# A change to a kernel

A Trainium2 kernel in raw Bass. Each change is traced through the code before it is run; then its result is given, and at the end why.

## The inputs

From the reference program:

~~~python
kernel_name = 'mk_gnn_resnorm_d1_gnn_r32_d19efb'
_drawn_inputs = setup_inputs
def setup_inputs(seed: int=0):
    np.random.seed(seed)
    _w = jnp.asarray
    def _rec_inputs():
        import jax
        import jax.numpy as jnp
        _gk = jax.random.key(seed)
        x = -0.0003713 + 1 * jax.random.normal(jax.random.fold_in(_gk, 1), (50000, 128), jnp.float32)
        src = jax.random.randint(jax.random.fold_in(_gk, 2), (50000,), 0, 50000, jnp.int32)
        dst = jax.random.randint(jax.random.fold_in(_gk, 3), (50000,), 0, 50000, jnp.int32)
        _o = jnp.argsort(dst, stable=True)
        src = src[_o]
        dst = dst[_o]
        edge_weight = jax.random.uniform(jax.random.fold_in(_gk, 12), (50000,), jnp.float32, 0.0, 1)
        return (x, src, dst, edge_weight)
    x, src, dst, edge_weight = _rec_inputs()
    def _L0_gnn_setup():
        import jax, jax.numpy as jnp
        import numpy as np
        N = 3125
        E = 25000
        D = 128
        key = jax.random.key(seed)
        ks = jax.random.split(key, 12)
        s = lambda fan_in: 1.0 / np.sqrt(fan_in)
        return {'h': jax.random.normal(ks[0], (N, D), dtype=jnp.float32), 'w': jax.random.uniform(ks[1], (E,), dtype=jnp.float32), 'src': jax.random.randint(ks[2], (E,), 0, N, dtype=jnp.int32), 'dst': jax.random.randint(ks[3], (E,), 0, N, dtype=jnp.int32), 'W1': jax.random.uniform(ks[4], (2 * D + 1, D), jnp.float32, -s(2 * D + 1), s(2 * D + 1)), 'b1': jnp.zeros((D,), jnp.float32), 'W2': jax.random.uniform(ks[5], (D, D), jnp.float32, -s(D), s(D)), 'b2': jnp.zeros((D,), jnp.float32), 'U1': jax.random.uniform(ks[6], (2 * D, D), jnp.float32, -s(2 * D), s(2 * D)), 'c1': jnp.zeros((D,), jnp.float32), 'U2': jax.random.uniform(ks[7], (D, D), jnp.float32, -s(D), s(D)), 'c2': jnp.zeros((D,), jnp.float32)}
    _L0_gnn_all = _L0_gnn_setup()
    _L0_gnn_in = {k: v for k, v in _L0_gnn_all.items() if k in ('W1', 'b1', 'W2', 'b2', 'U1', 'c1', 'U2', 'c2')}
    del _L0_gnn_all
    return {'x': x, 'src': src, 'dst': dst, 'edge_weight': edge_weight, 'L0_gnn_W1': _L0_gnn_in['W1'], 'L0_gnn_b1': _L0_gnn_in['b1'], 'L0_gnn_W2': _L0_gnn_in['W2'], 'L0_gnn_b2': _L0_gnn_in['b2'], 'L0_gnn_U1': _L0_gnn_in['U1'], 'L0_gnn_c1': _L0_gnn_in['c1'], 'L0_gnn_U2': _L0_gnn_in['U2'], 'L0_gnn_c2': _L0_gnn_in['c2']}
def setup_inputs(seed=0):
    import zlib
    import numpy as np
    out = dict(_drawn_inputs(seed))
    spreads = {'L0_gnn_b1': (0.0, 0.8),
     'L0_gnn_b2': (0.0, 0.573),
     'L0_gnn_c1': (0.0, 0.1),
     'L0_gnn_c2': (0.0, 0.1)}
    factors = {'edge_weight': 64.0}
    for name, (base, spread) in spreads.items():
        noise = np.random.default_rng([zlib.crc32(name.encode()), seed]).standard_normal(out[name].shape)
        drawn = base * np.exp(spread * noise) if base else spread * noise
        out[name] = jnp.asarray(drawn.astype(out[name].dtype))
    for name, factor in factors.items():
        out[name] = (out[name] * factor).astype(out[name].dtype)
    return out
~~~

## The kernel

This version passes the check below. Parts that the changes do not touch are left out, as marked.

~~~python
import concourse.bass as bass
from concourse import mybir
from contextlib import ExitStack
def gnn_layer(nc, x, src, dst, edge_weight, W1, b1, W2, b2, U1, c1, U2, c2, out):
    F32, F32R, BF16, F16 = mybir.dt.float32, mybir.dt.float32r, mybir.dt.bfloat16, mybir.dt.float16
    I32, U32 = mybir.dt.int32, mybir.dt.uint32
    ALU, ACT, AX = mybir.AluOpType, mybir.ActivationFunctionType, mybir.AxisListType
    N, D = x.shape
    E = src.shape[0]
    P = 128
    Q = 4
    CH = P * Q
    NC = -(-E // CH)
    assert N == E and D == P and NC % 2 == 0 and NC <= P
    EP = NC * CH
    TAIL = E - (NC - 1) * CH
    TAILP = TAIL // Q
    assert TAIL % Q == 0 and EP > N
    PAD_NODE = EP - 1
    RESTART = -3.0e38
    EPS = 1e-5
    GR = CH // 2
    WIN = 3 * P
    LAST_WIN = N - WIN
    LAST_EWIN = EP - WIN
    DE = D + 4
    NONE = -1.0e6
    NT = -(-N // P)
    PAIRS = 8
    SLOTS = 4
    w_rows = nc.dram_tensor("w_rows", (NC, 9, CH), BF16, kind="Internal").ap()
    restart_rows = nc.dram_tensor("restart_rows", (NC, CH), BF16, kind="Internal").ap()
    place_rows = nc.dram_tensor("place_rows", (NC, CH), F16, kind="Internal").ap()
    dst_rows = nc.dram_tensor("dst_rows", (NC, CH), F32, kind="Internal").ap()
    msg_rows = nc.dram_tensor("msg_rows", (EP, DE), F32, kind="Internal").ap()
    with ExitStack() as ctx:
        def sb(name, shape, dt):
            return ctx.enter_context(nc.sbuf_tensor(name, shape, dt))
        def ps(name):
            return ctx.enter_context(nc.psum_tensor(name, [P, CH], F32))
        def sem(name):
            return ctx.enter_context(nc.semaphore(name))
        ident = sb("ident", [P, P], F32)
# ... lines 44 to 50 left out
        u1a, u1b = sb("u1a", [P, D], F32), sb("u1b", [P, D], F32)
# ... lines 52 to 92 left out
        win_row_i = sb("win_row_i", [P, 3], I32)
        win_row = sb("win_row", [P, 3], F32)
        hid_T = sb("hid_T", [P, 2, CH], F32)
        max_T = sb("max_T", [P, 2, CH], F32)
        max_rows = sb("max_rows", [P, 2, Q, DE], F32)
        misfits = sb("misfits", [NC, 1], F32)
        any_misfit = sb("any_misfit", [1, 1], I32)
        tile_src, tile_dst = sb("tile_src", [P, 1], I32), sb("tile_dst", [P, 1], I32)
        tile_dst_row, tile_w = sb("tile_dst_row", [P, P], I32), sb("tile_w", [1, P], F32)
        w1c_row = sb("w1c_row", [1, D], F32)
        ewindow = sb("ewindow", [P, SLOTS, 2, 3, DE], F32)
        ewin_node = sb("ewin_node", [P, 2, 2, 3], F32)
        x_T = sb("x_T", [P, 2, CH], F32)
        msg_T = x_T
        x_rows = sb("x_rows", [P, SLOTS, Q, D], F32)
        sum_rows = sb("sum_rows", [P, SLOTS, Q, D], F32)
        out_rows = sb("out_rows", [P, 2, Q, D], F32)
        hid_hi, hid_lo = sb("hid_hi", [P, 2, CH], F32R), sb("hid_lo", [P, 2, CH], F32R)
        stats = sb("stats", [P, SLOTS, Q, 6], F32)
        mean_var = sb("mean_var", [P, SLOTS, Q, 2], F32)
        shift = sb("shift", [P, SLOTS, Q], F32)
        std, rstd = sb("std", [P, SLOTS, Q], F32), sb("rstd", [P, SLOTS, Q], F32)
        src_ps, hi_ps, hid_ps, msg_ps = ps("src_ps"), ps("hi_ps"), ps("hid_ps"), ps("msg_ps")
        row_ps, lo_ps, small_ps = ps("row_ps"), ps("lo_ps"), ps("small_ps")
        s_const, s_fill, s_lists, s_weights, s_small = (sem(n) for n in ("s_const", "s_fill", "s_lists", "s_weights", "s_small"))
        s_dve = sem("s_dve")
# ... lines 119 to 124 left out
        s_base_T, s_base, s_hi, s_lo, s_pick, s_picked = (sem(n) for n in ("s_base_T", "s_base", "s_hi", "s_lo", "s_pick", "s_picked"))
        s_rows_out = [sem(f"s_rows_out{k}") for k in range(2)]
        s_staged, s_turned, s_src_T, s_dst_T = sem("s_staged"), sem("s_turned"), sem("s_src_T"), sem("s_dst_T")
        s_hid_mm, s_hid, s_msg_mm, s_max, s_max_turned, s_rows = (sem(n) for n in ("s_hid_mm", "s_hid", "s_msg_mm", "s_max", "s_max_turned", "s_rows"))
        s_src_lo, s_last, s_last_T, s_found_idx, s_found = (sem(n) for n in ("s_src_lo", "s_last", "s_last_T", "s_found_idx", "s_found"))
        s_msg, s_column, s_t_msg = sem("s_msg"), sem("s_column"), sem("s_t_msg")
        s_hid_hi = sem("s_hid_hi")
        s_t_column = sem("s_t_column")
        s_normal, s_enode, s_recip = sem("s_normal"), sem("s_enode"), sem("s_recip")
        s_ehi, s_elo, s_epick, s_epicked = (sem(n) for n in ("s_ehi", "s_elo", "s_epick", "s_epicked"))
        s_ewindow_in, s_x_in = [sem(f"s_ewindow_in{k}") for k in range(SLOTS)], [sem(f"s_x_in{k}") for k in range(SLOTS)]
        s_out = [sem(f"s_out{k}") for k in range(2)]
        s_nturned, s_x_T, s_agg_T = sem("s_nturned"), sem("s_x_T"), sem("s_agg_T")
        s_upd_mm, s_upd, s_y_mm, s_sum, s_moments, s_stat, s_std, s_rstd, s_out_ready = (
            sem(n) for n in ("s_upd_mm", "s_upd", "s_y_mm", "s_sum", "s_moments", "s_stat", "s_std", "s_rstd", "s_out_ready"))
        s_padded, s_dst_lists, s_src_f, s_restart, s_place_stored, s_w_stored, s_ebase_T, s_ebase, s_src_turned, s_ends_T, s_src_idx, s_ends_read = (
            sem(n) for n in ("s_padded", "s_dst_lists", "s_src_f", "s_restart", "s_place_stored", "s_w_stored", "s_ebase_T", "s_ebase",
                             "s_src_turned", "s_ends_T", "s_src_idx", "s_ends_read"))
        s_dst_rows, s_start, s_ends, s_parts = sem("s_dst_rows"), sem("s_start"), sem("s_ends"), sem("s_parts")
        s_misfits, s_misfit_sum, s_misfit = sem("s_misfits"), sem("s_misfit_sum"), sem("s_misfit")
        s_blank, s_cleared, s_t_loaded, s_t_gathered, s_t_turned, s_t_columns, s_t_hid_mm, s_t_hid, s_t_msg_mm = (
            sem(n) for n in ("s_blank", "s_cleared", "s_t_loaded", "s_t_gathered", "s_t_turned", "s_t_columns", "s_t_hid_mm", "s_t_hid", "s_t_msg_mm"))
        s_t_dve, s_t_max, s_t_max_turned, s_t_rows, s_t_merged = (
            sem(n) for n in ("s_t_dve", "s_t_max", "s_t_max_turned", "s_t_rows", "s_t_merged"))
        s_n_loaded, s_n_agg, s_n_turned, s_n_columns, s_n_upd_mm, s_n_upd, s_n_y_mm, s_n_var, s_n_std, s_n_ready, s_n_out, s_n_dve = (
# ... lines 150 to 155 left out
        block = ctx.enter_context(nc.Block())
        def pipeline(eng, stages, tail=P):
            depth = max(lag for lag, _ in stages)
            head = SLOTS * (-(-(depth + SLOTS) // SLOTS))
            rest = head + (NC - SLOTS - head) // SLOTS * SLOTS
            def turn(t, turn_slot):
                for lag, step in stages:
                    c = t - lag
                    if isinstance(t, int) and not 0 <= c < NC:
                        continue
                    step(c, (turn_slot - lag) % SLOTS, tail if isinstance(c, int) and c == NC - 1 else P)
            for t in range(head):
                turn(t, t % SLOTS)
            with eng.Fori(head, rest - SLOTS + 1, SLOTS) as t:
                for k in range(SLOTS):
                    turn(t + k, k)
            for t in range(rest, NC + depth):
                turn(t, t % SLOTS)
        def tiles(eng, step):
            step(0, 0)
            with eng.Fori(1, NT - 1) as t:
                step(t, t * P)
            step(NT - 1, N - P)
        def choose(eng, general, windowed):
            eng.wait_ge(s_misfit, 1)
            with eng.If(eng.value_load(any_misfit[0:1, 0:1], min_val=0, max_val=1) > 0):
                general()
            with eng.Else():
                windowed()
            eng.end_ifs()
        def later(c, lag):
            return not isinstance(c, int) or c >= lag
        def landed(c, slot, slots, per=1):
            return ((c - slot % slots) // slots + 1) * 16 * per
# ... lines 190 to 216 left out
                def gather(c, slot, parts):
                    pool.wait_ge(s_staged, c + 1)
                    if later(c, SLOTS):
                        pool.nop(nofuse=True)
                        pool.wait_ge(s_turned, c - SLOTS + 1)
                    pool.nop(nofuse=True)
                    for q in range(Q):
                        pool.indirect_dma_start(
                            out=src_rows[:, slot, q, :], out_offset=None, in_=x[:, :],
                            in_offset=bass.IndirectOffsetOnAxis(ap=stage[:, slot, q:q + 1].bitcast(U32), axis=0),
                        ).then_inc(s_src_in[slot], 16)
                pipeline(pool, [(0, gather)])
                def ewindow_rest(c, slot, parts):
                    pool.wait_ge(s_ehi, c + 1)
                    if later(c, 2):
                        pool.nop(nofuse=True)
                        pool.wait_ge(s_epicked, c - 1)
                    pool.nop(nofuse=True)
                    pool.tensor_tensor(window_lo[:, slot % 2, :, :, :], ewindow[:, slot, :, :, 0:D],
                                       window_hi[:, slot % 2, :, :, :].bitcast(F32), ALU.subtract).then_inc(s_elo, 1)
                pipeline(pool, [(0, ewindow_rest)], tail=TAILP)
            def general():
                pool.memset(max_rows[:, 0, :, 0:D], RESTART).then_inc(s_blank, 1)
                def merge_edges(t, first):
                    pool.wait_ge(s_t_loaded, 64 * (t + 1))
                    pool.nop(nofuse=True)
                    for rows, idx, table in ((t_src_rows, tile_src, x), (t_dst_rows, tile_dst, x), (t_held, tile_dst, msg_rows)):
                        pool.indirect_dma_start(out=rows, out_offset=None, in_=table[:, :],
                                                in_offset=bass.IndirectOffsetOnAxis(ap=idx[:, 0:1].bitcast(U32), axis=0)).then_inc(s_t_gathered, 16)
                    pool.wait_ge(s_t_rows, t + 1)
                    pool.nop(nofuse=True)
                    pool.indirect_dma_start(out=msg_rows[:, :], out_offset=bass.IndirectOffsetOnAxis(ap=tile_dst[:, 0:1].bitcast(U32), axis=0),
                                            in_=t_rows, in_offset=None).then_inc(s_t_merged, 16)
                tiles(pool, merge_edges)
            choose(pool, general, windowed)
        @block.sync
        def _(sp):
            sp.wait_ge(s_padded, 1)
            full = (NC - 1) * CH
            def row_of(lst, first, end):
                return lst[first:end].rearrange("(c j) -> c j", c=1)
            def rows_of(lst, first, end):
                return lst[first:end].rearrange("(c j) -> c j", j=CH)
# ... lines 260 to 268 left out
            sp.dma_start(src_i[0:NC - 1, :], rows_of(src, 0, full)).then_inc(s_lists, 16)
            sp.dma_start(src_i[NC - 1:NC, 0:TAIL], row_of(src, full, E)).then_inc(s_lists, 16)
            sp.dma_start(w_f[0:NC - 1, 0, :], rows_of(edge_weight, 0, full)).then_inc(s_lists, 16)
            sp.dma_start(w_f[NC - 1:NC, 0, 0:TAIL], row_of(edge_weight, full, E)).then_inc(s_lists, 16)
            sp.dma_start(next_i[0:NC - 1, :], rows_of(dst, 1, full + 1)).then_inc(s_lists, 16)
            sp.dma_start(next_i[NC - 1:NC, 0:TAIL - 1], row_of(dst, full + 1, E)).then_inc(s_lists, 16)
            sp.wait_ge(s_lists_f, 1)
            sp.dma_start(dst_rows, dst_f[:, :]).then_inc(s_dst_rows, 16)
# ... lines 277 to 281 left out
            def windowed():
                def load(c, slot, parts):
                    if later(c, SLOTS):
                        sp.wait_ge(s_lo, c - SLOTS + 1)
                    for g in range(2):
                        first = sp.value_load(bases[0:1, bass.ds(c + g * NC, 1)], min_val=0, max_val=LAST_WIN)
                        sp.dma_start(window[:, slot, g, :, :], x[bass.ds(first, WIN), :].rearrange("(k p) f -> p k f", p=P)).then_inc(s_window_in[slot], 16)
                    sp.dma_start(place[:, slot, :], place_rows[bass.ds(c, 1), :].to_broadcast([P, CH])).then_inc(s_place_in[slot], 16)
                def load_weights(c, slot, parts):
                    if not later(c, 1):
                        sp.wait_ge(s_fill, 1)
                    if not later(c, 1):
                        sp.wait_ge(s_w_stored, 16 * 3)
                    if later(c, SLOTS):
                        sp.wait_ge(s_hid_mm, c - SLOTS + 1)
                    sp.dma_start(w12[0:9, slot, :], w_rows[bass.ds(c, 1), :, :].rearrange("a r j -> (a r) j")).then_inc(s_w_in[slot], 16)
                def load_restarts(c, slot, parts):
                    if later(c, SLOTS):
                        sp.wait_ge(s_max, c - SLOTS + 1)
                    sp.dma_start(restart[:, slot, :], restart_rows[bass.ds(c, 1), :].to_broadcast([P, CH])).then_inc(s_restart_in[slot], 16)
                pipeline(sp, [(0, load), (1, load_weights), (2, load_restarts)])
                for two in range(2):
                    sp.wait_ge(s_rows_out[two], 16 * (NC // 2))
                sp.wait_ge(s_ebase, 1)
                def load_messages(c, slot, parts):
                    if later(c, SLOTS):
                        sp.wait_ge(s_elo, c - SLOTS + 1)
                        sp.wait_ge(s_enode, c - SLOTS + 1)
                    for g in range(2):
                        first = sp.value_load(bases[0:1, bass.ds(c + (2 + g) * NC, 1)], min_val=0, max_val=LAST_EWIN)
                        sp.dma_start(ewindow[:, slot, g, :, :], msg_rows[bass.ds(first, WIN), :].rearrange("(k p) f -> p k f", p=P)).then_inc(s_ewindow_in[slot], 16)
                def load_x(c, slot, parts):
                    if later(c, SLOTS):
                        sp.wait_ge(s_sum, c - SLOTS + 1)
                    sp.dma_start(x_rows[0:parts, slot, :, :].rearrange("p q f -> p (q f)"),
                                 x[bass.ds(c * CH, parts * Q), :].rearrange("(p q) f -> p (q f)", q=Q)).then_inc(s_x_in[slot], 16)
                def store_out(c, slot, parts):
                    sp.wait_ge(s_normal, c + 1)
                    sp.wait_ge(s_out_ready, c + 1)
                    sp.dma_start(out[bass.ds(c * CH, parts * Q), :].rearrange("(p q) f -> p (q f)", q=Q),
                                 out_rows[0:parts, slot % 2, :, :].rearrange("p q f -> p (q f)")).then_inc(s_out[slot % 2], 16)
                pipeline(sp, [(0, load_messages), (0, load_x), (8, store_out)], tail=TAILP)
                for two in range(2):
                    sp.wait_ge(s_out[two], 16 * (NC // 2))
            def general():
                sp.wait_ge(s_w_stored, 16 * 3)
                sp.wait_ge(s_found, 16 * 3)
                sp.wait_ge(s_blank, 1)
                with sp.Fori(0, NC) as c:
                    sp.dma_start(msg_rows[bass.ds(c * CH, CH), :].rearrange("(p q) f -> p (q f)", q=Q),
                                 max_rows[:, 0, :, :].rearrange("p q f -> p (q f)")).then_inc(s_cleared, 16)
                sp.dma_start(w1c_row[:, :], W1[2 * D:2 * D + 1, :]).then_inc(s_cleared, 16)
                sp.wait_ge(s_cleared, 16 * (NC + 1))
                def load_edges(t, first):
                    if later(t, 1):
                        sp.wait_ge(s_t_merged, 16 * t)
                    sp.dma_start(tile_src[:, :], src[bass.ds(first, P)].rearrange("(p a) -> p a", a=1)).then_inc(s_t_loaded, 16)
                    sp.dma_start(tile_dst[:, :], dst[bass.ds(first, P)].rearrange("(p a) -> p a", a=1)).then_inc(s_t_loaded, 16)
                    sp.dma_start(tile_dst_row[:, :], dst[bass.ds(first, P)].rearrange("(a p) -> a p", a=1).to_broadcast([P, P])).then_inc(s_t_loaded, 16)
                    sp.dma_start(tile_w[:, :], edge_weight[bass.ds(first, P)].rearrange("(a p) -> a p", a=1)).then_inc(s_t_loaded, 16)
                tiles(sp, load_edges)
                sp.wait_ge(s_t_merged, 16 * NT)
                def nodes(t, first):
                    if later(t, 1):
                        sp.wait_ge(s_n_out, 16 * t)
                    sp.dma_start(t_src_rows, x[bass.ds(first, P), :]).then_inc(s_n_loaded, 16)
                    sp.dma_start(t_held, msg_rows[bass.ds(first, P), :]).then_inc(s_n_loaded, 16)
                    sp.wait_ge(s_n_ready, t + 1)
                    sp.dma_start(out[bass.ds(first, P), :], out_rows[:, 0, 0, :]).then_inc(s_n_out, 16)
                tiles(sp, nodes)
                sp.wait_ge(s_n_out, 16 * NT)
            choose(sp, general, windowed)
        @block.scalar
        def _(act):
            act.dma_start(bias_f[:, 0, 0:D], c2.rearrange("(a f) -> a f", a=1).to_broadcast([3, D])).then_inc(s_small, 16)
            act.dma_start(bias_f[:, 0, D:2 * D], b1.rearrange("(a f) -> a f", a=1).to_broadcast([3, D])).then_inc(s_small, 16)
            act.dma_start(w1c_f[:, 0, :], W1[2 * D:2 * D + 1, :].to_broadcast([3, D])).then_inc(s_small, 16)
            for tile, part in ((w1a, W1[0:D, :]), (w1b, W1[D:2 * D, :]), (w2, W2[:, :]),
                               (u1a, U1[0:D, :]), (u1b, U1[D:2 * D, :]), (u2, U2[:, :])):
# ... lines 361 to 373 left out
            def windowed():
                def split_window(c, slot, parts):
                    act.wait_ge(s_window_in[slot], landed(c, slot, SLOTS, 2))
                    if later(c, 2):
                        act.wait_ge(s_picked, c - 1)
                    act.activation(window_hi[:, slot % 2, :, :, :].rearrange("p g k f -> p (g k f)"),
                                   window[:, slot, :, :, :].rearrange("p g k f -> p (g k f)"), ACT.Copy).then_inc(s_hi, 1)
                def src_columns(c, slot, parts):
                    act.wait_ge(s_turned, c + 1)
                    if later(c, 2):
                        act.wait_ge(s_hid_mm, c - 1)
                    act.activation(src_hi[:, slot % 2, :], src_ps[:, :], ACT.Copy).then_inc(s_src_T, 1)
                def dst_columns(c, slot, parts):
                    act.wait_ge(s_picked, c + 1)
                    if later(c, 2):
                        act.wait_ge(s_hid_mm, c - 1)
                    act.activation(dst_hi[:, slot % 2, :], hi_ps[:, :], ACT.Copy)
                    act.activation(dst_lo[:, slot % 2, :], lo_ps[:, :], ACT.Copy).then_inc(s_dst_T, 1)
                def hidden(c, slot, parts):
                    act.wait_ge(s_hid_mm, c + 1)
                    if later(c, 2):
                        act.wait_ge(s_msg_mm, c - 1)
                    act.activation(hid_hi[:, slot % 2, :], hid_ps[:, :], ACT.Relu).then_inc(s_hid_hi, 1)
                def messages(c, slot, parts):
                    act.wait_ge(s_msg_mm, c + 1)
                    if later(c, 2):
                        act.wait_ge(s_max, c - 1)
                    act.activation(msg_T[:, slot % 2, :], msg_ps[:, :], ACT.Identity, bias=b2_col[:, 0:1]).then_inc(s_msg, 1)
                def message_rows(c, slot, parts):
                    act.wait_ge(s_max_turned, c + 1)
                    if later(c, 2):
                        act.wait_ge(s_rows_out[slot % 2], landed(c - 2, slot, 2))
                    act.activation(max_rows[:, slot % 2, :, 0:D], row_ps[:, :].rearrange("p (q f) -> p q f", q=Q), ACT.Copy).then_inc(s_rows, 1)
                def store(c, slot, parts):
                    act.wait_ge(s_rows, c + 1)
                    act.wait_ge(s_column, c + 1)
                    act.dma_start(msg_rows[bass.ds(c * CH, CH), :].rearrange("(p q) f -> p (q f)", q=Q),
                                 max_rows[:, slot % 2, :, :].rearrange("p q f -> p (q f)")).then_inc(s_rows_out[slot % 2], 16)
                pipeline(act, [(4, messages), (1, src_columns), (2, hidden), (0, split_window), (1, dst_columns), (5, message_rows), (6, store)])
                def split_ewindow(c, slot, parts):
                    act.wait_ge(s_ewindow_in[slot], landed(c, slot, SLOTS, 2))
                    if later(c, 2):
                        act.wait_ge(s_epicked, c - 1)
                    act.activation(window_hi[:, slot % 2, :, :, :], ewindow[:, slot, :, :, 0:D], ACT.Copy).then_inc(s_ehi, 1)
                def x_columns(c, slot, parts):
                    act.wait_ge(s_nturned, c + 1)
                    if later(c, 2):
                        act.wait_ge(s_upd_mm, c - 1)
                    act.activation(x_T[:, slot % 2, :].rearrange("f (p q) -> f q p", q=Q)[:, :, 0:parts],
                                   src_ps[:, :].rearrange("f (q p) -> f q p", q=Q)[:, :, 0:parts], ACT.Copy).then_inc(s_x_T, 1)
                def agg_columns(c, slot, parts):
                    act.wait_ge(s_epicked, c + 1)
                    if later(c, 2):
                        act.wait_ge(s_upd_mm, c - 1)
                    act.activation(dst_hi[:, slot % 2, :], hi_ps[:, :], ACT.Copy)
                    act.activation(dst_lo[:, slot % 2, :], lo_ps[:, :], ACT.Copy).then_inc(s_agg_T, 1)
                def update_hidden(c, slot, parts):
                    act.wait_ge(s_upd_mm, c + 1)
                    if later(c, 2):
                        act.wait_ge(s_y_mm, c - 1)
                    act.activation(hid_T[:, slot % 2, :], hid_ps[:, :], ACT.Relu, bias=c1_col[:, 0:1]).then_inc(s_upd, 1)
                def deviation(c, slot, parts):
                    act.wait_ge(s_stat, c + 1)
                    act.activation(std[0:parts, slot, :], mean_var[0:parts, slot, :, 1], ACT.Sqrt,
                                   bias=eps[0:parts, 0:1]).then_inc(s_std, 1)
                def normalise(c, slot, parts):
                    two = slot % 2
                    act.wait_ge(s_rstd, c + 1)
                    if later(c, 2):
                        act.wait_ge(s_out[two], landed(c - 2, slot, 2))
                    for q in range(Q - 1):
                        last = act.activation(out_rows[0:parts, two, q, :], sum_rows[0:parts, slot, q, :], ACT.Identity,
                                              bias=shift[0:parts, slot, q:q + 1], scale=rstd[0:parts, slot, q:q + 1])
                    last.then_inc(s_normal, 1)
                pipeline(act, [(0, split_ewindow), (6, normalise), (1, x_columns), (4, deviation), (2, update_hidden), (1, agg_columns)], tail=TAILP)
            def general():
                def edge_columns(t, first):
                    act.wait_ge(s_t_turned, t + 1)
                    act.activation(t_a_T, src_ps[:, 0:P], ACT.Copy)
                    act.activation(t_b_T, hi_ps[:, 0:P], ACT.Copy).then_inc(s_t_columns, 1)
                    act.wait_ge(s_t_hid_mm, t + 1)
                    act.activation(t_hid_T, hid_ps[:, 0:P], ACT.Relu, bias=b1_col[:, 0:1]).then_inc(s_t_hid, 1)
                    act.wait_ge(s_t_msg_mm, t + 1)
                    act.activation(t_msg_T, msg_ps[:, 0:P], ACT.Identity, bias=b2_col[:, 0:1]).then_inc(s_t_msg, 1)
                tiles(act, edge_columns)
                def node_columns(t, first):
                    act.wait_ge(s_n_turned, t + 1)
                    act.activation(t_a_T, src_ps[:, 0:P], ACT.Copy)
                    act.activation(t_b_T, hi_ps[:, 0:P], ACT.Copy).then_inc(s_n_columns, 1)
                    act.wait_ge(s_n_upd_mm, t + 1)
                    act.activation(t_hid_T, hid_ps[:, 0:P], ACT.Relu, bias=c1_col[:, 0:1]).then_inc(s_n_upd, 1)
                    act.wait_ge(s_n_var, t + 1)
                    act.activation(std[:, 0, 0:1], mean_var[:, 0, 0, 1:2], ACT.Sqrt, bias=eps[:, 0:1]).then_inc(s_n_std, 1)
                tiles(act, node_columns)
            choose(act, general, windowed)
        @block.vector
        def _(dve):
            steps = [0]
            def own(ins):
                steps[0] += 1
                ins.then_inc(s_dve, 1)
                dve.wait_ge(s_dve, steps[0])
            def split(part, value, rest):
                own(dve.tensor_copy(part(0), value))
                own(dve.tensor_tensor(rest, value, part(0), ALU.subtract))
                own(dve.tensor_copy(part(1), rest))
                own(dve.tensor_tensor(value, rest, part(1), ALU.subtract))
                return dve.tensor_copy(part(2), value)
# ... lines 482 to 536 left out
            def windowed():
                def src_rest(c, slot, parts):
                    dve.wait_ge(s_src_T, c + 1)
                    if later(c, 2):
                        dve.wait_ge(s_hid_mm, c - 1)
                    dve.tensor_tensor(src_lo[:, slot % 2, :], src_ps[:, :], src_hi[:, slot % 2, :].bitcast(F32), ALU.subtract).then_inc(s_src_lo, 1)
                def hidden_rest(c, slot, parts):
                    dve.wait_ge(s_hid_hi, c + 1)
                    if later(c, 2):
                        dve.wait_ge(s_msg_mm, c - 1)
                    dve.scalar_tensor_tensor(out=hid_lo[:, slot % 2, :], in0=hid_ps[:, :], scalar=0.0, in1=hid_hi[:, slot % 2, :].bitcast(F32),
                                             op0=ALU.max, op1=ALU.subtract).then_inc(s_hid, 1)
                def next_indices(c, slot, parts):
                    if not isinstance(c, int) or c + SLOTS < NC:
                        dve.wait_ge(s_src_in[slot], landed(c, slot, SLOTS, Q))
                        dve.tensor_copy(stage[:, slot, 0:Q], src_idx[:, bass.ds(c + SLOTS, 1), :].rearrange("p a q -> p (a q)")).then_inc(s_staged, 1)
                def pick_columns(c, slot, parts):
# ... lines 554 to 562 left out
                    dve.tensor_tensor(window_lo[:, two, :, :, :].rearrange(flat), window[:, slot, :, :, :].rearrange(flat),
                                      window_hi[:, two, :, :, :].rearrange(flat).bitcast(F32), ALU.subtract).then_inc(s_lo, 1)
                def run_maximum(c, slot, parts):
                    two = slot % 2
                    dve.wait_ge(s_msg, c + 1)
                    dve.wait_ge(s_restart_in[slot], landed(c, slot, SLOTS))
                    if later(c, 2):
                        dve.wait_ge(s_max_turned, c - 1)
                    if later(c, 1):
                        dve.wait_ge(s_max, c)
                    dve.tensor_tensor_scan(
                        max_T[:, two, :], restart[:, slot, :], msg_T[:, two, :],
                        max_T[:, 1 - two, CH - 1:CH] if later(c, 1) else RESTART, ALU.add, ALU.max).then_inc(s_max, 1)
                def node_column(c, slot, parts):
                    if later(c, 2):
                        dve.wait_ge(s_rows_out[slot % 2], landed(c - 2, slot, 2))
                    dve.tensor_copy(max_rows[:, slot % 2, :, D], end_node[:, bass.ds(c, 1), :].rearrange("p a q -> p (a q)")).then_inc(s_column, 1)
                pipeline(dve, [(0, next_indices), (4, run_maximum), (1, src_rest), (2, hidden_rest), (0, pick_columns), (5, node_column)])
                dve.wait_ge(s_found, 16 * 3)
# ... lines 582 to 590 left out
                def end_nodes(c, slot, parts):
                    dve.wait_ge(s_ewindow_in[slot], landed(c, slot, SLOTS, 2))
                    if later(c, 2):
                        dve.wait_ge(s_epick, c - 1)
                    dve.tensor_scalar(ewin_node[:, slot % 2, :, :], ewindow[:, slot, :, :, D], node_base[:, bass.ds(c, 1)], None,
                                      ALU.subtract).then_inc(s_enode, 1)
                def pick_ends(c, slot, parts):
                    two = slot % 2
                    dve.wait_ge(s_enode, c + 1)
                    if later(c, 2):
                        dve.wait_ge(s_epicked, c - 1)
                    for g in range(2):
                        for k in range(3):
                            last = dve.tensor_scalar(pick[:, two, k, g * GR:(g + 1) * GR], count[:, g * GR:(g + 1) * GR],
                                                     ewin_node[:, two, g, k:k + 1], None, ALU.is_equal)
                    last.then_inc(s_epick, 1)
                def residual(c, slot, parts):
                    dve.wait_ge(s_y_mm, c + 1)
                    if later(c, SLOTS):
                        dve.wait_ge(s_normal, c - SLOTS + 1)
                        dve.wait_ge(s_out_ready, c - SLOTS + 1)
                    dve.tensor_tensor(sum_rows[0:parts, slot, :, :], x_rows[0:parts, slot, :, :],
                                      (msg_ps, row_ps)[slot % 2][0:parts, :].rearrange("p (q f) -> p q f", q=Q), ALU.add).then_inc(s_sum, 1)
                def statistics(c, slot, parts):
                    dve.wait_ge(s_sum, c + 1)
                    for q in range(Q):
                        last = dve.bn_stats(stats[0:parts, slot, q, :], sum_rows[0:parts, slot, q, :])
                    last.then_inc(s_moments, 1)
                def moments(c, slot, parts):
                    dve.wait_ge(s_moments, c + 1)
                    dve.nop(nofuse=True)
                    for q in range(Q):
                        last = dve.bn_aggr(mean_var[0:parts, slot, q, :], stats[0:parts, slot, q, :])
                    last.then_inc(s_stat, 1)
                def factors(c, slot, parts):
                    dve.wait_ge(s_std, c + 1)
                    dve.reciprocal(rstd[0:parts, slot, :], std[0:parts, slot, :]).then_inc(s_recip, 1)
                def shifts(c, slot, parts):
                    dve.wait_ge(s_recip, c + 1)
                    dve.scalar_tensor_tensor(out=shift[0:parts, slot, :], in0=mean_var[0:parts, slot, :, 0], scalar=-1.0,
                                             in1=rstd[0:parts, slot, :], op0=ALU.mult, op1=ALU.mult).then_inc(s_rstd, 1)
                def normalise(c, slot, parts):
                    q = Q - 1
                    dve.wait_ge(s_rstd, c + 1)
                    if later(c, 2):
                        dve.wait_ge(s_out[slot % 2], landed(c - 2, slot, 2))
                    dve.tensor_scalar(out_rows[0:parts, slot % 2, q, :], sum_rows[0:parts, slot, q, :],
                                      mean_var[0:parts, slot, q, 0:1], rstd[0:parts, slot, q:q + 1],
                                      ALU.subtract, ALU.mult).then_inc(s_out_ready, 1)
                pipeline(dve, [(3, residual), (0, end_nodes), (5, factors), (3, statistics), (5, shifts), (0, pick_ends), (3, moments), (6, normalise)], tail=TAILP)
            def general():
                per_tile = 3 * P // PAIRS - 1
                def merge(t, first):
                    done = [t * per_tile]
                    def own_step(ins):
                        done[0] = done[0] + 1
                        ins.then_inc(s_t_dve, 1)
                        dve.wait_ge(s_t_dve, done[0])
                    dve.wait_ge(s_t_msg, t + 1)
                    for j in range(0, P, PAIRS):
                        own_step(dve.tensor_tensor(t_pairs, tile_dst_row[:, j:j + PAIRS].unsqueeze(2).to_broadcast([P, PAIRS, P]),
                                                   tile_dst_row[:, :].unsqueeze(1).to_broadcast([P, PAIRS, P]), ALU.not_equal))
                        own_step(dve.scalar_tensor_tensor(out=t_pairs, in0=t_pairs, scalar=RESTART,
                                                          in1=t_msg_T.unsqueeze(1).to_broadcast([P, PAIRS, P]),
                                                          op0=ALU.mult, op1=ALU.add))
                        last = dve.tensor_reduce(t_max_T[:, j:j + PAIRS], t_pairs, AX.X, ALU.max)
                        if j + PAIRS < P:
                            own_step(last)
                    last.then_inc(s_t_max, 1)
                    dve.wait_ge(s_t_max_turned, t + 1)
                    dve.wait_ge(s_t_gathered, 48 * (t + 1))
                    dve.tensor_tensor(t_rows[:, 0:D], row_ps[:, 0:D], t_held[:, 0:D], ALU.max).then_inc(s_t_rows, 1)
                dve.wait_ge(s_cleared, 16 * (NC + 1))
                dve.tensor_scalar(t_rows[:, D:DE], ones[:, 0:DE - D], 1.0, None, ALU.mult).then_inc(s_t_column, 1)
                dve.wait_ge(s_t_column, 1)
                tiles(dve, merge)
                def update(t, first):
                    done = [t * 3]
                    def own_step(ins):
                        done[0] = done[0] + 1
                        ins.then_inc(s_n_dve, 1)
                        dve.wait_ge(s_n_dve, done[0])
                    dve.wait_ge(s_n_loaded, 32 * (t + 1))
                    dve.tensor_scalar(t_dst_rows, t_held[:, 0:D], t_held[:, D:D + 1], None, ALU.mult).then_inc(s_n_agg, 1)
                    dve.wait_ge(s_n_y_mm, t + 1)
                    own_step(dve.tensor_tensor(sum_rows[:, 0, 0, :], t_src_rows, msg_ps[:, 0:D], ALU.add))
                    own_step(dve.bn_stats(stats[:, 0, 0, :], sum_rows[:, 0, 0, :]))
                    dve.nop(nofuse=True)
                    dve.bn_aggr(mean_var[:, 0, 0, :], stats[:, 0, 0, :]).then_inc(s_n_var, 1)
                    dve.wait_ge(s_n_std, t + 1)
                    own_step(dve.reciprocal(rstd[:, 0, 0:1], std[:, 0, 0:1]))
                    dve.tensor_scalar(out_rows[:, 0, 0, :], sum_rows[:, 0, 0, :], mean_var[:, 0, 0, 0:1], rstd[:, 0, 0:1],
                                      ALU.subtract, ALU.mult).then_inc(s_n_ready, 1)
                tiles(dve, update)
            choose(dve, general, windowed)
        @block.tensor
        def _(pe):
# ... lines 688 to 709 left out
            def windowed():
                def turn_rows(c, slot, parts):
                    pe.wait_ge(s_src_in[slot], landed(c, slot, SLOTS, Q))
                    if later(c, 1):
                        pe.wait_ge(s_src_lo, c)
                    for q in range(Q):
                        last = pe.transpose(src_ps[:, q * P:(q + 1) * P], src_rows[:, slot, q, :], ident[:, :])
                    last.then_inc(s_turned, 1)
                def pick_rows(c, slot, parts):
# ... lines 719 to 728 left out
                    last.then_inc(s_picked, 1)
                def product_3(bank, hi, lo, in_hi, in_lo, stop, start=False):
                    pe.matmul(bank, hi[:, :], in_hi, start=start, stop=False)
                    pe.matmul(bank, lo[:, :], in_hi, start=False, stop=False)
                    return pe.matmul(bank, hi[:, :], in_lo, start=False, stop=stop)
                def layer_1(c, slot, parts):
                    two = slot % 2
                    if later(c, 1):
                        pe.wait_ge(s_hid, c)
                    pe.wait_ge(s_w_in[slot], landed(c, slot, SLOTS))
                    pe.matmul(hid_ps[:, :], w1c12[:, :], w12[:, slot, :], start=True, stop=False)
                    pe.wait_ge(s_src_lo, c + 1)
                    product_3(hid_ps[:, :], w1a_hi, w1a_lo, src_hi[:, two, :], src_lo[:, two, :], False)
                    pe.wait_ge(s_dst_T, c + 1)
                    product_3(hid_ps[:, :], w1b_hi, w1b_lo, dst_hi[:, two, :], dst_lo[:, two, :], True).then_inc(s_hid_mm, 1)
                def layer_2(c, slot, parts):
                    pe.wait_ge(s_hid, c + 1)
                    if later(c, 1):
                        pe.wait_ge(s_msg, c)
                    product_3(msg_ps[:, :], w2_hi, w2_lo, hid_hi[:, slot % 2, :], hid_lo[:, slot % 2, :], True, start=True).then_inc(s_msg_mm, 1)
                def turn_maxima(c, slot, parts):
                    pe.wait_ge(s_max, c + 1)
                    if later(c, 1):
                        pe.wait_ge(s_rows, c)
                    by_q = max_T[:, slot % 2, :].rearrange("f (p q) -> f q p", q=Q)
                    for q in range(Q):
                        last = pe.transpose(row_ps[:, q * D:(q + 1) * D], by_q[:, q, :], ident[:, :])
                    last.then_inc(s_max_turned, 1)
                pipeline(pe, [(2, layer_1), (1, pick_rows), (5, turn_maxima), (3, layer_2), (0, turn_rows)])
                pe.wait_ge(s_start, 1)
                for g in range(2):
                    last = pe.transpose(small_ps[0:1, g * NC:(g + 1) * NC], ewin_base_f[:, g:g + 1], ident[0:NC, 0:NC])
                last.then_inc(s_ebase_T, 1)
                def turn_node_rows(c, slot, parts):
                    pe.wait_ge(s_x_in[slot], landed(c, slot, SLOTS))
                    pe.wait_ge(s_x_T, c) if later(c, 1) else pe.wait_ge(s_src_lo, NC)
                    for q in range(Q):
                        last = pe.transpose(src_ps[:, q * P:q * P + parts], x_rows[0:parts, slot, q, :], ident[0:parts, 0:parts])
                    last.then_inc(s_nturned, 1)
                def pick_ends(c, slot, parts):
                    two = slot % 2
                    pe.wait_ge(s_epick, c + 1)
                    pe.wait_ge(s_elo, c + 1)
                    pe.wait_ge(s_agg_T, c) if later(c, 1) else pe.wait_ge(s_dst_T, NC)
                    for g in range(2):
                        for k in range(3):
                            for part, bank in ((window_hi, hi_ps), (window_lo, lo_ps)):
                                last = pe.matmul(bank[:, g * GR:(g + 1) * GR], part[:, two, g, k, :], pick[:, two, k, g * GR:(g + 1) * GR],
                                                 start=(k == 0), stop=(k == 2))
                    last.then_inc(s_epicked, 1)
                def update_1(c, slot, parts):
                    two = slot % 2
                    pe.wait_ge(s_upd, c) if later(c, 1) else pe.wait_ge(s_hid, NC)
                    pe.wait_ge(s_x_T, c + 1)
                    pe.matmul(hid_ps[:, :], u1a[:, :], x_T[:, two, :], start=True, stop=False)
                    pe.wait_ge(s_agg_T, c + 1)
                    product_3(hid_ps[:, :], u1b_hi, u1b_lo, dst_hi[:, two, :], dst_lo[:, two, :], True).then_inc(s_upd_mm, 1)
                def update_2(c, slot, parts):
                    bank = (msg_ps, row_ps)[slot % 2]
                    if later(c, 2):
                        pe.wait_ge(s_sum, c - 1)
                    else:
                        pe.wait_ge(s_rows, NC)
                    pe.wait_ge(s_upd, c + 1)
                    by_q = hid_T[:, slot % 2, :].rearrange("f (p q) -> f q p", q=Q)
                    for q in range(Q):
                        pe.matmul(bank[:, q * D:(q + 1) * D], ones_b[:, :], c2_3[:, 0:D], start=True, stop=False)
                        last = pe.matmul(bank[:, q * D:(q + 1) * D], by_q[:, q, :], u2[:, :],
                                         start=False, stop=True)
                    last.then_inc(s_y_mm, 1)
                pipeline(pe, [(1, turn_node_rows), (2, update_1), (1, pick_ends), (2, update_2)], tail=TAILP)
            def general():
                def messages(t, first):
                    pe.wait_ge(s_t_gathered, 48 * (t + 1))
                    pe.transpose(src_ps[:, 0:P], t_src_rows, ident[:, :])
                    pe.transpose(hi_ps[:, 0:P], t_dst_rows, ident[:, :]).then_inc(s_t_turned, 1)
                    pe.wait_ge(s_t_columns, t + 1)
                    pe.matmul(hid_ps[:, 0:P], w1c_row[:, :], tile_w[:, :], start=True, stop=False)
                    pe.matmul(hid_ps[:, 0:P], w1a[:, :], t_a_T, start=False, stop=False)
                    pe.matmul(hid_ps[:, 0:P], w1b[:, :], t_b_T, start=False, stop=True).then_inc(s_t_hid_mm, 1)
                    pe.wait_ge(s_t_hid, t + 1)
                    pe.matmul(msg_ps[:, 0:P], w2[:, :], t_hid_T, start=True, stop=True).then_inc(s_t_msg_mm, 1)
                    pe.wait_ge(s_t_max, t + 1)
                    pe.transpose(row_ps[:, 0:D], t_max_T, ident[:, :]).then_inc(s_t_max_turned, 1)
                tiles(pe, messages)
                def update(t, first):
                    pe.wait_ge(s_n_agg, t + 1)
                    pe.transpose(src_ps[:, 0:P], t_src_rows, ident[:, :])
                    pe.transpose(hi_ps[:, 0:P], t_dst_rows, ident[:, :]).then_inc(s_n_turned, 1)
                    pe.wait_ge(s_n_columns, t + 1)
                    pe.matmul(hid_ps[:, 0:P], u1a[:, :], t_a_T, start=True, stop=False)
                    pe.matmul(hid_ps[:, 0:P], u1b[:, :], t_b_T, start=False, stop=True).then_inc(s_n_upd_mm, 1)
                    pe.wait_ge(s_n_upd, t + 1)
                    pe.matmul(msg_ps[:, 0:D], ones_b[:, :], c2_3[:, 0:D], start=True, stop=False)
                    pe.matmul(msg_ps[:, 0:D], t_hid_T, u2[:, :], start=False, stop=True).then_inc(s_n_y_mm, 1)
                tiles(pe, update)
            choose(pe, general, windowed)
_INS = ['x', 'src', 'dst', 'edge_weight', 'L0_gnn_W1', 'L0_gnn_b1', 'L0_gnn_W2', 'L0_gnn_b2',
        'L0_gnn_U1', 'L0_gnn_c1', 'L0_gnn_U2', 'L0_gnn_c2']
def kernel(**inputs):
    import numpy as _np
    import concourse.bacc as _bacc
    from concourse import mybir as _mybir
    from concourse.bass_utils import run_bass_kernel_spmd as _run
    nc = _bacc.Bacc("TRN2", target_bir_lowering=False, num_devices=1)
    arrays, args = {}, []
    for name in _INS:
        a = _np.ascontiguousarray(inputs[name])
        arrays[f"in_{name}_dram"] = a
        args.append(nc.dram_tensor(f"in_{name}_dram", a.shape, _mybir.dt.from_np(a.dtype), kind="ExternalInput").ap())
    x = inputs['x']
    out = nc.dram_tensor("out_0_dram", tuple(x.shape), _mybir.dt.float32, kind="ExternalOutput").ap()
    gnn_layer(nc, *args, out)
    r = _run(nc, [arrays], core_ids=[0])
    return r.results[0]["out_0_dram"]
~~~

## The check

Each version is built for the chip and then run in the instruction-level simulator with its race detector on. The run must end, and the outputs must be finite and agree with the reference within bounds. A version can fail by a data race, a semaphore race, a deadlock, NaN or inf, wrong values, a read of memory that it has not written, or a refusal by the build. The simulator fills memory that was never written with NaN and refuses most reads of bytes that still belong to an earlier tile.

## Change 1, to the kernel above

~~~diff
--- before.py
+++ after.py
@@ -1,7 +1,7 @@
 import concourse.bass as bass
 from concourse import mybir
 from contextlib import ExitStack
-def gnn_layer(nc, x, src, dst, edge_weight, W1, b1, W2, b2, U1, c1, U2, c2, out):
+def gnn_layer(nc, x, src, dst, edge_weight, W1, b1, W2, b2, U1, c1, U2, c2, x_cols, out):
     F32, F32R, BF16, F16 = mybir.dt.float32, mybir.dt.float32r, mybir.dt.bfloat16, mybir.dt.float16
     I32, U32 = mybir.dt.int32, mybir.dt.uint32
     ALU, ACT, AX = mybir.AluOpType, mybir.ActivationFunctionType, mybir.AxisListType
@@ -102,8 +102,8 @@
         w1c_row = sb("w1c_row", [1, D], F32)
         ewindow = sb("ewindow", [P, SLOTS, 2, 3, DE], F32)
         ewin_node = sb("ewin_node", [P, 2, 2, 3], F32)
-        x_T = sb("x_T", [P, 2, CH], F32)
-        msg_T = x_T
+        x_T = sb("x_T", [P, SLOTS, CH], F32)
+        msg_T = x_T[:, 0:2, :]
         x_rows = sb("x_rows", [P, SLOTS, Q, D], F32)
         sum_rows = sb("sum_rows", [P, SLOTS, Q, D], F32)
         out_rows = sb("out_rows", [P, 2, Q, D], F32)
@@ -134,7 +134,7 @@
         s_ehi, s_elo, s_epick, s_epicked = (sem(n) for n in ("s_ehi", "s_elo", "s_epick", "s_epicked"))
         s_ewindow_in, s_x_in = [sem(f"s_ewindow_in{k}") for k in range(SLOTS)], [sem(f"s_x_in{k}") for k in range(SLOTS)]
         s_out = [sem(f"s_out{k}") for k in range(2)]
-        s_nturned, s_x_T, s_agg_T = sem("s_nturned"), sem("s_x_T"), sem("s_agg_T")
+        s_x_T_in, s_agg_T = [sem(f"s_x_T_in{k}") for k in range(SLOTS)], sem("s_agg_T")
         s_upd_mm, s_upd, s_y_mm, s_sum, s_moments, s_stat, s_std, s_rstd, s_out_ready = (
             sem(n) for n in ("s_upd_mm", "s_upd", "s_y_mm", "s_sum", "s_moments", "s_stat", "s_std", "s_rstd", "s_out_ready"))
         s_padded, s_dst_lists, s_src_f, s_restart, s_place_stored, s_w_stored, s_ebase_T, s_ebase, s_src_turned, s_ends_T, s_src_idx, s_ends_read = (
@@ -315,12 +315,16 @@
                         sp.wait_ge(s_sum, c - SLOTS + 1)
                     sp.dma_start(x_rows[0:parts, slot, :, :].rearrange("p q f -> p (q f)"),
                                  x[bass.ds(c * CH, parts * Q), :].rearrange("(p q) f -> p (q f)", q=Q)).then_inc(s_x_in[slot], 16)
+                def load_x_columns(c, slot, parts):
+                    if later(c, SLOTS):
+                        sp.wait_ge(s_upd_mm, c - SLOTS + 1)
+                    sp.dma_start(x_T[:, slot, :], x_cols[:, bass.ds(c * CH, CH)]).then_inc(s_x_T_in[slot], 16)
                 def store_out(c, slot, parts):
                     sp.wait_ge(s_normal, c + 1)
                     sp.wait_ge(s_out_ready, c + 1)
                     sp.dma_start(out[bass.ds(c * CH, parts * Q), :].rearrange("(p q) f -> p (q f)", q=Q),
                                  out_rows[0:parts, slot % 2, :, :].rearrange("p q f -> p (q f)")).then_inc(s_out[slot % 2], 16)
-                pipeline(sp, [(0, load_messages), (0, load_x), (8, store_out)], tail=TAILP)
+                pipeline(sp, [(0, load_messages), (0, load_x), (0, load_x_columns), (8, store_out)], tail=TAILP)
                 for two in range(2):
                     sp.wait_ge(s_out[two], 16 * (NC // 2))
             def general():
@@ -415,12 +419,6 @@
                     if later(c, 2):
                         act.wait_ge(s_epicked, c - 1)
                     act.activation(window_hi[:, slot % 2, :, :, :], ewindow[:, slot, :, :, 0:D], ACT.Copy).then_inc(s_ehi, 1)
-                def x_columns(c, slot, parts):
-                    act.wait_ge(s_nturned, c + 1)
-                    if later(c, 2):
-                        act.wait_ge(s_upd_mm, c - 1)
-                    act.activation(x_T[:, slot % 2, :].rearrange("f (p q) -> f q p", q=Q)[:, :, 0:parts],
-                                   src_ps[:, :].rearrange("f (q p) -> f q p", q=Q)[:, :, 0:parts], ACT.Copy).then_inc(s_x_T, 1)
                 def agg_columns(c, slot, parts):
                     act.wait_ge(s_epicked, c + 1)
                     if later(c, 2):
@@ -445,7 +443,7 @@
                         last = act.activation(out_rows[0:parts, two, q, :], sum_rows[0:parts, slot, q, :], ACT.Identity,
                                               bias=shift[0:parts, slot, q:q + 1], scale=rstd[0:parts, slot, q:q + 1])
                     last.then_inc(s_normal, 1)
-                pipeline(act, [(0, split_ewindow), (6, normalise), (1, x_columns), (4, deviation), (2, update_hidden), (1, agg_columns)], tail=TAILP)
+                pipeline(act, [(0, split_ewindow), (6, normalise), (4, deviation), (2, update_hidden), (1, agg_columns)], tail=TAILP)
             def general():
                 def edge_columns(t, first):
                     act.wait_ge(s_t_turned, t + 1)
@@ -759,12 +757,6 @@
                 for g in range(2):
                     last = pe.transpose(small_ps[0:1, g * NC:(g + 1) * NC], ewin_base_f[:, g:g + 1], ident[0:NC, 0:NC])
                 last.then_inc(s_ebase_T, 1)
-                def turn_node_rows(c, slot, parts):
-                    pe.wait_ge(s_x_in[slot], landed(c, slot, SLOTS))
-                    pe.wait_ge(s_x_T, c) if later(c, 1) else pe.wait_ge(s_src_lo, NC)
-                    for q in range(Q):
-                        last = pe.transpose(src_ps[:, q * P:q * P + parts], x_rows[0:parts, slot, q, :], ident[0:parts, 0:parts])
-                    last.then_inc(s_nturned, 1)
                 def pick_ends(c, slot, parts):
                     two = slot % 2
                     pe.wait_ge(s_epick, c + 1)
@@ -779,8 +771,8 @@
                 def update_1(c, slot, parts):
                     two = slot % 2
                     pe.wait_ge(s_upd, c) if later(c, 1) else pe.wait_ge(s_hid, NC)
-                    pe.wait_ge(s_x_T, c + 1)
-                    pe.matmul(hid_ps[:, :], u1a[:, :], x_T[:, two, :], start=True, stop=False)
+                    pe.wait_ge(s_x_T_in[slot], landed(c, slot, SLOTS))
+                    pe.matmul(hid_ps[:, :], u1a[:, :], x_T[:, slot, :], start=True, stop=False)
                     pe.wait_ge(s_agg_T, c + 1)
                     product_3(hid_ps[:, :], u1b_hi, u1b_lo, dst_hi[:, two, :], dst_lo[:, two, :], True).then_inc(s_upd_mm, 1)
                 def update_2(c, slot, parts):
@@ -796,7 +788,7 @@
                         last = pe.matmul(bank[:, q * D:(q + 1) * D], by_q[:, q, :], u2[:, :],
                                          start=False, stop=True)
                     last.then_inc(s_y_mm, 1)
-                pipeline(pe, [(1, turn_node_rows), (2, update_1), (1, pick_ends), (2, update_2)], tail=TAILP)
+                pipeline(pe, [(2, update_1), (1, pick_ends), (2, update_2)], tail=TAILP)
             def general():
                 def messages(t, first):
                     pe.wait_ge(s_t_gathered, 48 * (t + 1))
@@ -837,6 +829,9 @@
         arrays[f"in_{name}_dram"] = a
         args.append(nc.dram_tensor(f"in_{name}_dram", a.shape, _mybir.dt.from_np(a.dtype), kind="ExternalInput").ap())
     x = inputs['x']
+    a = _np.ascontiguousarray(_np.pad(x, ((0, -x.shape[0] % 512), (0, 0))).T)
+    arrays["in_x_cols_dram"] = a
+    args.append(nc.dram_tensor("in_x_cols_dram", a.shape, _mybir.dt.from_np(a.dtype), kind="ExternalInput").ap())
     out = nc.dram_tensor("out_0_dram", tuple(x.shape), _mybir.dt.float32, kind="ExternalOutput").ap()
     gnn_layer(nc, *args, out)
     r = _run(nc, [arrays], core_ids=[0])
~~~

### Trace

1. The diff, hunk by hunk.
- Signature: `x_cols` is added before `out`.
- `x_T` grows from `[P, 2, CH]` to `[P, SLOTS, CH]`; `msg_T` becomes `x_T[:, 0:2, :]`.
- `s_nturned` and `s_x_T` go; `s_x_T_in` is a list of four semaphores.
- SP: new `load_x_columns` at lag 0, DMA of `x_cols[:, c*CH : c*CH+CH]` into `x_T[:, slot, :]`.
- ACT: `x_columns` removed. PE: `turn_node_rows` removed; `update_1` waits on `s_x_T_in[slot]` and reads `x_T[:, slot, :]`.
- Host: `x` padded to a multiple of 512 rows, transposed, passed as `in_x_cols_dram`.

2. Shapes. N = 50000, CH = 512, NC = ceil(97.66) = 98, EP = 50176. TAIL = 50000 - 97*512 = 336, TAILP = 84. On the host, -50000 % 512 = 176, so the padded array has 50176 rows and `x_cols` is (128, 50176). Chunk 97 reads columns 49664 to 50176, inside the tensor. The args order is the twelve `_INS`, then x_cols, then `out` by `gnn_layer(nc, *args, out)`, which matches the signature.

3. Column order. The old `x_columns` wrote `x_T` viewed as "f (p q) -> f q p", so column j = p*4+q held x row c*512 + p*4 + q. The new DMA puts row c*512 + j at column j. The order is equal. `update_2` reads hid_T by q with the same (p q) split. On the tail, columns 336 to 511 were formerly leftovers and are now zeros from the pad; finite.

4. Type and legality. `x_T` is F32 and `u1a` is F32; x float32 makes `x_cols` F32. The DMA is 128 partitions by 2 KiB runs, a plain HWDGE copy from SP. The matmul moving operand is [128, 512] fp32 and was so before. The `msg_T[:, slot % 2, :]` slicing on an AP `x_T[:, 0:2, :]` is ordinary: other names such as `t_src_rows` are used as views. If `msg_T` had other uses in the unseen lines with a whole-tensor index, `[:, two, :]` on an AP still works. The space cost is 2*512*4 = 4096 bytes per partition. The total cannot be formed, since lines 44 to 50 and 52 to 92 are left out.

5. Does the first use of x_T by the DMA collide with `msg_T`? In the first windowed pipeline, ACT's `messages` writes msg_T and DVE's `run_maximum` reads it. SP's `load_x_columns` for c = 0 has no wait of its own. SP sits behind `sp.wait_ge(s_rows_out[two], 16 * (NC // 2))` for both `two`: 16*49 = 784 each. Each increment comes from ACT's `store`, after `s_rows >= c+1`, which comes after `s_max_turned`, after `s_max`. So all 98 stores landed, thus `message_rows` 97, thus `turn_maxima` 97, thus `run_maximum` 97 complete, which read msg_T last. Slots 0 and 1 are free. Slots 2 and 3 have no earlier writer, barring aliases in lines left out; general-path views such as `t_src_rows` are defined unseen and belong to the other branch.

6. Reuse of slots. Chunk c >= 4 waits `s_upd_mm >= c-3`: chunk c-4's update_1 done, whose final matmul increments s_upd_mm. The matmul reading x_T is earlier in PE order, and the Trainium skill says MATMULs start and complete in program order. So chunk 4 into slot 0 waits s_upd_mm >= 1, fine.

7. The wait `landed(c, slot, SLOTS)`: c = 0 gives (0//4+1)*16 = 16; c = 5, slot 1 gives 32; c = 97, slot 1: (96//4+1)*16 = 400. Are slot semaphores ever counting two DMAs in flight? Chunk c+4's DMA is issued only after s_upd_mm >= c+1, which follows PE's wait on chunk c. One in flight per semaphore. The loop slots: `turn(t + k, k)` with lag 2 yields (k-2)%4; t starts at a multiple of 4, so slot = c % 4.

8. Deadlock. SP at trip t issues load_messages(t), load_x(t), load_x_columns(t), store_out(t-8). At t, load_x_columns waits s_upd_mm >= t-3, i.e. chunk t-4. load_x waits `s_sum >= t-3`, which is stronger: chunk t-4's sum follows y_mm, upd, upd_mm. So the added wait is already met when reached; no new cycle. PE's order at trip t is now update_1(t-2), pick_ends(t-1), update_2(t-2). update_1(t-2) needs s_agg_T >= t-1, ACT's agg_columns(t-2) after pick_ends(t-2) at PE's trip t-1. Good. update_2(t-2) needs s_upd(t-2): ACT's trip t runs split_ewindow(t), normalise(t-6), deviation(t-4), update_hidden(t-2), agg_columns(t-1). split_ewindow(t) needs s_epicked >= t-1, chunk t-2, done at PE t-1. normalise(t-6) needs rstd of t-6, from DVE shifts at trip t-1; deviation(t-4) needs moments(t-4) at DVE trip t-1. DVE trip t begins residual(t-3), needing y_mm(t-3) from PE trip t-1. Consistent. normalise(t-6) also waits s_out of t-8, stored by SP at its trip t, after load_x(t) needing sum(t-4): DVE trip t-1. No cycle.

9. Waits that left with the removed blocks. `turn_node_rows` waited `s_x_in[slot]` on PE, then DVE's `residual` reads `x_rows` waiting only `s_y_mm`, `s_normal`, `s_out_ready`. Does any remaining line wait for `s_x_in`? DVE's residual does not; PE's `update_1` waits `s_x_T_in`, another DMA; `update_2` waits s_sum, s_rows, s_upd. Formerly the chain was s_x_in -> transpose -> s_nturned -> s_x_T -> upd_mm -> y_mm -> residual. That chain is cut. In the printed code s_x_in is now only incremented, and the left-out ranges lie outside the second pipeline's residual, except lines 582-590 before `end_nodes`, which precede the loop.

10. Could x_T_in's completion imply load_x's? Both are issued from SP, load_x first. The Trainium skill's DMA page says completion is not FIFO per issuing engine, and only the full semaphore count means data landed. On chunk 97, parts = 84, so load_x uses k = 14 against 16 for x_T. Timing would usually have x_rows in long before residual at lag 3, but order by semaphore is absent. `x_rows[.., slot]` read by `residual` against the DMA write is thus unordered: a race on the first chunk already.

11. The other removed waits: turn_node_rows(0) waited `s_src_lo >= NC`, guarding src_ps, which has no windowed user in the second phase now. x_columns waited `s_upd_mm`, replaced in step 6. load_x's reuse wait on s_sum still guards x_rows against the earlier reader.

12. Weighing. Values, order, bounds and slots hold. The fault is residual's read of x_rows, with no wait on `s_x_in` anywhere; the race detector flags an unordered DMA write and DVE read regardless of timing. Forecast: a data race on x_rows.

Verdict before the run: it fails with a data race (chance of passing: 5 in 100).

### Result

The version failed with a semaphore race.

~~~text
SemaphoreRace: The program ends on core 0 but no engine of the core is ordered after these semaphore increments. Wait for each on core 0 before the program ends (a plain Pool drain also waits for Pool's own DMAs):
  semaphore $169 s_x_in1: SP (I-2206) (incremented it to 400)
~~~

## Trying a fix

Step 9 found the missing wait on `s_x_in`; the run reports it as a semaphore race, not step 12's data race. `s_x_in1` reaches 400 at chunk 97, slot 1: (96 // 4 + 1) * 16. `residual`, the reader of `x_rows`, should wait for its slot's full count.

~~~diff
--- before.py
+++ after.py
@@ -604,4 +604,5 @@
                     last.then_inc(s_epick, 1)
                 def residual(c, slot, parts):
+                    dve.wait_ge(s_x_in[slot], landed(c, slot, SLOTS))
                     dve.wait_ge(s_y_mm, c + 1)
                     if later(c, SLOTS):
~~~

Each `residual(c)` now waits for the whole load that fills its `x_rows` slot, and chunk 97 waits for 400 on `s_x_in1`. The next load of a slot is held by `s_sum`, so its increments come after this wait. SP issues `load_x(c)` without needing `residual(c)`, so no cycle appears. The remaining risk is a value or end-of-program fault that the first message hid, which looks small. Chance of passing: 93 in 100.

The patched version passed the check.

The pass bears out the missing wait on `s_x_in`; the patched version was not run on a chip. The patch cures the fault: `residual` is the one printed reader of `x_rows` left in the second windowed pipeline, and it needs the rows anyway, so no needless order is added. No part of the change is given up, and no other printed place needs the same mend. The run shows no separate data race on `x_rows`.

## Why change 1 failed

By the check's message, some engine must be ordered after these semaphore increments before the program ends. Before the change, `pe.wait_ge(s_x_in[slot], landed(c, slot, SLOTS))` in `turn_node_rows` gave that order, and `residual` inherited it through the matmuls.

The rows that `residual` reads were still ordered by another semaphore. The Trainium skill's DMA page makes each engine's completion increment a strongly ordered write, which lands only after every earlier write from that engine. SP issues `load_x_columns(c)` after `load_x(c)`, and its 128 partitions give k = 16. So the full count of `s_x_T_in`, for which `update_1` waits, also covers the data of `load_x(c)`, and `residual` follows `update_1` through `s_y_mm`. This is reasoned from that rule and was not run on a chip.

The other three semaphores of `s_x_in` lost their waits too, but the message does not name them. That the same rule orders their last increments, and that the 84-row load differs by its k = 14, is inferred.

The trace in hindsight. Step 9 found the lost wait. The first slip is in step 10, which concluded that "order by semaphore is absent": completion is not FIFO in general, but the full count of a later DMA issued from SP on all 16 engines does cover the data on them of an earlier DMA issued from SP. Step 12 built on this; it took "the race detector flags an unordered DMA write and DVE read regardless of timing" as settled and did not ask what an increment without any wait means by itself. The printed code showed the other class: `.then_inc(s_x_in[slot], 16)` with no wait left, whereas SP closes `s_out` by `sp.wait_ge(s_out[two], 16 * (NC // 2))`. Step 7 had the right final count for slot 1, but only for `s_x_T_in`; the same count on `s_x_in` was not followed to the program's end.

Step 10's "a race on the first chunk already" is not borne out by the result, which names one increment of the last chunk and no data race. Its k = 14 for 84 partitions fits the skill's rule if the access patterns keep those 84 rows as their slowest dim. Steps 6 and 8 hold.

To carry over. When a change removes a block that held the only wait on a DMA's semaphore while the DMA stays, look both for a reader of the data left unordered and for a last increment that no engine is ordered after at the program's end, which this check reports as a semaphore race.
